# A change to a kernel

A Trainium2 kernel in raw Bass. Each change is traced through the code before it is run; then its result is given, and at the end why.

## The kernel

This version passes the check below. Parts that the changes do not touch are left out, as marked.

~~~python
import concourse.bass as bass
from concourse import mybir
from contextlib import ExitStack
def build_gnn(nc, x, src, dst, src_rows, dst_rows, dst_heads, head_cols, edge_quads, W1, b1, g1, be1, W2, b2, Wu, bu, gn, bn, M1, c1, M2, c2, out):
    f32, bf16, i32, i16 = mybir.dt.float32, mybir.dt.bfloat16, mybir.dt.int32, mybir.dt.int16
    ALU = mybir.AluOpType
    ACT = mybir.ActivationFunctionType
    X = mybir.AxisListType.X
    EPS = 1e-5
    N, F = x.shape
    ED = W1.shape[0] - F
    BLOCKS, BC = src.shape[1], src.shape[2]
    EB = 128 * BC
    UN = 4
    ROUNDS = -(-BLOCKS // UN)
    WIN = 40
# ... lines 17 to 19 left out
    TP = max(t for t in range(1, 129) if N % t == 0)
    T = N // TP
    Q = 4
    CH = 20 if T % 20 == 0 else Q
    CHUNKS = T // CH
    BQ = CH // Q
# ... lines 26 to 30 left out
    NT = -(-N // 128)
    TILES = 79
    T0 = NT - TILES
    GB = 78
# ... lines 35 to 46 stand in the diff
    with ctx:
        def sb(name, shape, dt=f32):
            return ctx.enter_context(nc.sbuf_tensor(name, shape, dt))
        def region(name, size):
            left = [sb(name, [128, size // 4]), 0]
            def view(shape, dt=f32):
                count = 1
                for n in shape[1:]:
                    count *= n
                words = (count * (2 if dt == bf16 else 4) + 3) // 4
                part = left[0][0:shape[0], left[1]:left[1] + words]
                left[1] += words
                assert left[1] <= size // 4, (name, left[1] * 4, size)
                if dt != f32:
                    part = part.bitcast(dt)[:, 0:count]
                if len(shape) > 2:
                    names = "abcd"[:len(shape) - 1]
                    part = part.rearrange(f"p ({' '.join(names)}) -> p {' '.join(names)}",
                                          **{k: n for k, n in zip(names[:-1], shape[1:-1])})
                return part
            def again(keep=0):
                left[1] = keep // 4
            return view, again
        def sem(name):
# ... lines 71 to 76 stand in the diff
        cT = sb("cT", [128, N + GW])
        src_all = sb("src_all", [128, BLOCKS, BC], i16)
        rel_all = sb("rel_all", [128, BLOCKS, BC], bf16)
        base_int = sb("base_int", [1, BLOCKS], i32)
        flag = sb("flag", [1, 1], i32)
        worst = sb("worst", [128, 8])
# ... lines 83 to 88 stand in the diff
        identb = sb("identb", [128, 128], bf16)
        off_i = sb("off_i", [128, NT], i32)
# ... lines 91 to 96 left out
        wu = sb("wu", [128, F])
# ... lines 98 to 104 left out
        rows = sb("rows", [1, 4, F])
        gb = sb("gb", [128, 2, F])
        ones = sb("ones", [1, 128])
        ident = sb("ident", [128, 128])
# ... lines 109 to 112 left out
        stat = sb("stat", [TP, 4, CH])
# ... lines 114 to 118 left out
        XB = T * F * 4
        UPD = XB + 5 * CH * F * 4 + 2 * Q * TP * 4
        SETUP = UPD + Q * F * 4
        room = max(SETUP + 4 * (COLS + 1) + 2 * COLS + 2 + 3 * 4 * KP + 1024, XB + 3 * HS * Q * TP * 4,
                   UPD + Q * F * 4 + GW * T * 2)
        view, again = region("node_buffers", room)
        xs = view([TP, T, F])
        xc = view([TP, CH, F])
        sqc = view([TP, CH, F])
        prow = view([TP, CH, F])
# ... lines 129 to 137 stand in the diff
        iol_i = view([128, 256], i32)
        ioh_i = view([128, 4 * T], i32)
        again(XB)
# ... lines 141 to 145 left out
        PAIR_SLOTS = 4
# ... lines 147 to 152 left out
        again(XB)
        HB = 3
        hid = view([128, HB, HS, Q * TP])
        feat = view([128, 2, Q * TP])
        again()
        cnt = [None] + [view([128, GW * T], bf16) for _ in range(2)]
# ... lines 159 to 166 stand in the diff
        part_i = view([128, KP], i32)
        part_f = view([128, KP])
# ... lines 169 to 171 left out
        again(SETUP)
# ... lines 173 to 176 left out
        view, again = region("edge_buffers", max(3 * F * T * 2, 3 * 4 * BLOCKS * BC + 1024))
        dst_all = view([128, BLOCKS, BC], i32)
        heads = view([128, BLOCKS, BC], i32)
# ... lines 180 to 195 left out
        hparts = view([TP, T, 3, F], bf16)
        ps = ctx.enter_context(nc.psum_tensor("ps", [128, 8, 512], f32))
        zp, tp, mp, ag = ([ps[:, 2 * k + i, :] for i in range(2)] for k in range(4))
        x_t = x.rearrange("(t p) f -> p t f", p=TP)
        out_t = out.rearrange("(t p) f -> p t f", p=TP)
        ptab_t = ptab.rearrange("(t p) f -> p t f", p=TP)
        xtab_t = xtab.rearrange("(t p) f -> p t f", p=TP)
        htab_t = htab.rearrange("(t p) f -> p t f", p=TP)
        def bcast(a, n):
            return a.unsqueeze(2).broadcast_to([a.shape[0], a.shape[1], n])
        def per_tile(a, n):
            return a.unsqueeze(1).broadcast_to([a.shape[0], n, a.shape[1]])
        NORM = 15
        def wait(eng, semaphore, value):
            if not isinstance(value, int) or value > 0:
                eng.wait_ge(semaphore, value)
# ... lines 212 to 222 left out
        RSTD = 12
        def rstd_step(v, k, total, y, t, result=None):
            if k == 0:
                return v.tensor_scalar(total, total, 1.0 / F, EPS, ALU.mult, ALU.add)
            if k == 1:
                return v.tensor_scalar(t.bitcast(i32), total.bitcast(i32), 1, None, ALU.logical_shift_right)
            if k == 2:
                return v.tensor_scalar(y.bitcast(i32), t.bitcast(i32), -1.0, float(0x5F3759DF), ALU.mult, ALU.add)
            if k % 3 == 0:
                return v.scalar_tensor_tensor(t, y, -0.5, y, ALU.mult, ALU.mult)
            if k % 3 == 1:
                return v.tensor_tensor(t, t, total, ALU.mult)
            return v.scalar_tensor_tensor(y if result is None or k + 1 < RSTD else result, t, 1.5, y, ALU.add, ALU.mult)
        def rstd(v, total, y, t, step, base):
            for k in range(RSTD):
                if k:
                    v.wait_ge(step, base + k)
                rstd_step(v, k, total, y, t).then_inc(step, 1)
            v.wait_ge(step, base + RSTD)
# ... lines 242 to 253 left out
        s_base = sem("block_bases_ready")
        s_test = sem("test_steps")
# ... lines 256 to 263 left out
        s_iota = sem("iota_ready")
# ... lines 265 to 267 left out
        s_wt = sem("worst_transposed")
# ... lines 269 to 283 left out
        with nc.Block() as block:
            @block.sync
            def _(sp):
# ... lines 287 to 337 left out
                sp.wait_ge(s_pst, 16 * CHUNKS)
                sp.wait_ge(s_pz, 16)
            @block.gpsimd
            def _(pool):
                pool.iota(iot[:, :], [[1, 128]], base=0, channel_multiplier=-1).then_inc(s_iota, 1)
                pool.iota(wint[:, :], [[1, WIN]], base=0, channel_multiplier=0).then_inc(s_iota, 1)
                pool.iota(number_i[:, :], [[0, 1]], base=0, channel_multiplier=1).then_inc(s_iota, 1)
                pool.iota(iol_i[:, :].rearrange("p (k e) -> p k e", e=2), [[1, 128], [0, 2]], base=0,
                          channel_multiplier=0).then_inc(s_iota, 1)
                pool.iota(ioh_i[:, 0:2 * T].rearrange("p (k e) -> p k e", e=2), [[1, T], [0, 2]], base=1,
# ... lines 348 to 353 stand in the diff
                    if k == 0:
                        pool.wait_ge(s_pl, 16 * g + 16)
                        pool.wait_ge(s_pz, 16)
                        return pool.tensor_copy(source, part_i[:, :])
                    if k == 1:
                        return pool.tensor_scalar(part_f[:, :], source, 1.0 / TP, -(TP - 1) / 2 / TP, ALU.mult, ALU.add)
# ... lines 360 to 380 left out
            def _(v):
# ... lines 382 to 384 left out
                v.memset(ones[:, :], 1.0).then_inc(s_const, 1)
                v.memset(hpad[:, :, 0:F], 0.0).then_inc(s_const, 1)
# ... lines 387 to 393 stand in the diff
                v.tensor_copy(winf[:, :], wint[:, :]).then_inc(s_const, 1)
                v.tensor_copy(iol[:, :, :].rearrange("p k e -> p (k e)"), iol_i[:, :]).then_inc(s_const, 1)
                v.tensor_copy(ioh[:, :, :].rearrange("p k e -> p (k e)"), ioh_i[:, :]).then_inc(s_const, 1)
                v.tensor_scalar(shift[:, :], number_i[:, :], 64.0, float(T + 1), ALU.is_ge, ALU.mult).then_inc(s_const, 1)
                def chunk(g):
                    v.wait_ge(s_x[g], 16)
                    xg = xs[:, g * CH:(g + 1) * CH, :]
                    v.tensor_reduce(stat[:, 0, :], xg, X, ALU.add).then_inc(s_norm, 1)
                    wait(v, s_norm, NORM * g + 1)
                    v.tensor_scalar(stat[:, 1, :], stat[:, 0, :], 1.0 / F, None, ALU.mult).then_inc(s_norm, 1)
# ... lines 404 to 435 left out
                def offsets():
                    v.wait_ge(s_dst, 16)
                    v.wait_ge(s_head, 16)
                    v.tensor_tensor(relc[:, :], columns_of(dst_all), columns_of(heads), ALU.subtract).then_inc(s_relc, 1)
                    v.wait_ge(s_relc, 1)
                    v.tensor_reduce(worst[:, 1:2], relc[:, :], X, ALU.max).then_inc(s_test, 1)
                def bases():
                    v.tensor_copy(base_int[:, :], heads[0:1, :, 0]).then_inc(s_base, 1)
                    v.tensor_tensor(rel_all[:, :, :], dst_all[:, :, :], bcast(heads[:, :, 0], BC),
# ... lines 445 to 451 stand in the diff
                    v.wait_ge(s_headk, 16)
                    v.tensor_copy(key_cnt[:, :], zp[1][0:125, 0:HEAD * KC]).then_inc(s_hk, 1)
                    for w in range(HEAD):
                        v.tensor_scalar(node[:, w, :], head_k[:, :], float(w), None, ALU.add).then_inc(s_hk, 1)
                    v.wait_ge(s_hk, 1 + HEAD)
                    v.tensor_scalar(node_hi[:, :, :], node[:, :, :], 1.0 / 128, -63.5 / 128, ALU.mult, ALU.add).then_inc(s_hk, 1)
                    v.wait_ge(s_hk, 2 + HEAD)
                    v.tensor_scalar(node_hi[:, :, :], node_hi[:, :, :], float(3 << 22), float(3 << 22),
                                    ALU.add, ALU.subtract).then_inc(s_hk, 1)
# ... lines 461 to 501 left out
                v.tensor_reduce(worst[:, 4:5], deg[:, :], X, ALU.max).then_inc(s_test, 1)
                v.wait_ge(s_tot, 1)
# ... lines 504 to 519 stand in the diff
            @block.scalar
            def _(a):
                def square(g):
                    wait(a, s_cen, 2 * g + 1)
                    a.activation(sqc[:, :, :], xc[:, :, :], ACT.Square).then_inc(s_sqd, 1)
                def relu(g):
                    wait(a, s_cen, 2 * g + 2)
                    wait(a, s_tr, BQ * g)
                    a.activation(hpad[:, :, F:2 * F], xc[:, :, :], ACT.Relu).then_inc(s_pad, 1)
# ... lines 529 to 559 left out
            def _(pe):
# ... lines 561 to 587 left out
                def chunk(g):
                    wait(pe, s_pad, g + 1)
                    turn(g, 0)
                    for q in range(BQ):
# ... lines 592 to 597 left out
                        for t in range(Q):
                            mm = pe.matmul(mp[q % 2][0:TP, t * F:(t + 1) * F], cols[F:2 * F, q % 2, t * TP:(t + 1) * TP],
# ... lines 600 to 606 left out
                for i in range(4 + BQ, HEAD * KC // HQ):
# ... lines 608 to 610 left out
                pe.matmul(ag[1][:, 0:NT], tri[:, :], deg[:, :], start=True, stop=False)
                pe.matmul(zp[0][:, 0:2 * F], ones[:, :], rows[:, 2:4, :].rearrange("o k f -> o (k f)"),
# ... lines 613 to 620 stand in the diff
                in_offset=bass.IndirectOffsetOnAxis(ap=idx[:, half, j, c:c + 1], axis=0)).then_inc(done, 16)
        def gather(pool, table, half, j, done):
            for c in range(BC):
                gather_column(pool, table, half, j, c, done)
        def edge_products(pe, j, o=None):
            o = zp[0] if o is None else o
            for k in range(QUADS):
                mm = pe.matmul(o[:, k * 4 * F:(k + 1) * 4 * F], ea[:, j, k, :], w1e[:, :], start=True, stop=True)
            return mm
        def transposes(pe, j, o=None):
            o = tp[0] if o is None else o
            for k in range(PAIRS):
                mm = pe.transpose(o[:, k * 128:(k + 1) * 128],
# ... lines 634 to 653 left out
        def one_hot(v, j, rel, of=None):
# ... lines 655 to 678 left out
        DB = 2 * UN
# ... lines 680 to 692 left out
        def flagged(eng):
            return eng.value_load(flag[0:1, 0:1], min_val=0, max_val=1)
# ... lines 695 to 706 left out
        g_mt = sem("l0_messages_by_feature")
# ... lines 708 to 711 left out
        g_even = sem("l0_even_sums_added")
        g_add = sem("l0_sums_added")
# ... lines 714 to 735 left out
        NORMED, TURN, HID, SECOND, FEAT, BACK, MSG, HOT, WSUM, WADD = 6, 8, 9, 10, 11, 12, 13, 12, 14, 15
        EARLY = 1
        AHEAD = 4
        def units_at(e, j, lag):
            at = e * DB + j - lag
            return range(units_before(at), units_before(at + 1))
        def tile_at(e, j, lag):
            at = e * DB + j - lag
            return tile_step.index(at) if at in tile_step else None
        def whole_round(e, j, back):
# ... lines 746 to 751 stand in the diff
                def step(e, j):
                    s, n = lagged(e, j, 0)
                    if there(n):
                        wait(sp, g_ep, n - UN + 1)
                        load_edges(sp, n, s, g_ea[s])
                    for u in units_at(e, j, STORE):
# ... lines 758 to 763 stand in the diff
                        sp.wait_ge(c_st[k], 16 * sum(u % STAGES == k for u in range(UNITS)))
            @block.gpsimd
            def _(pool):
# ... lines 767 to 785 left out
            def _(pe):
# ... lines 787 to 811 left out
                def step(e, j):
# ... lines 813 to 830 left out
                    if there(n):
                        wait(pe, g_mt, n + 1)
                        wait(pe, g_msg, n)
                        back_transposes(pe, (j - BACK) % 2).then_inc(g_bt, 1)
# ... lines 835 to 840 stand in the diff
                        second_products(pe, s).then_inc(g_m, 1)
                    for u in units[1:2]:
                        pairs(u, 1)
                    b = tile_at(e, j, KEYS_TURN)
                    if b is not None:
                        turn_keys(b)
                with pe.If(flagged(pe) == 0):
                    for j in range(EARLY):
                        edges(0, j)
                    rounds(step, WSUM)
            @block.scalar
            def _(a):
                def squares(e, j):
                    half, q = whole_round(e, j, 1)
                    if in_rounds(q):
                        wait(a, g_z, min(q * UN + UN, BLOCKS) if isinstance(q, int) else q * UN + UN)
                        wait(a, g_red, q)
                        a.activation(sq[:, :, :, :].rearrange("p j c f -> p (j c f)"),
                                     zb[:, half, :, :, :].rearrange("p j c f -> p (j c f)"), ACT.Square).then_inc(g_sq, 1)
# ... lines 860 to 871 left out
                def step(e, j):
# ... lines 873 to 891 left out
                    if there(n):
# ... lines 893 to 898 stand in the diff
                    b = tile_at(e, j, KEYS_TURN)
                    if b is not None:
                        copy_keys(b)
                with a.If(flagged(a) == 0):
                    for q in range(2):
                        indices_of_round(a, q, q).then_inc(g_idx, 1)
                    rounds(step, MSG)
            @block.vector
            def _(v):
                def squares_summed(e, j):
                    _, q = whole_round(e, j, 1)
                    if in_rounds(q):
                        wait(v, g_sq, q + 1)
                        wait(v, g_n, q * UN)
                        v.tensor_reduce(st[:, 0, :], sq[:, :, :, :].rearrange("p j c f -> p (j c) f"), X,
                                        ALU.add).then_inc(g_red, 1)
                def chain(e, j, k):
                    _, q = whole_round(e, j, 1)
# ... lines 917 to 959 left out
                def count_hots(u):
                    b, at = u // GPS, slice(u % GPS * GP, (u % GPS + 1) * GP)
# ... lines 962 to 967 left out
                def step(e, j):
# ... lines 969 to 971 left out
                        mask(b)
# ... lines 973 to 978 stand in the diff
                        z_ready(e, j)
# ... lines 980 to 995 left out
                        normalised(e, j)
# ... lines 997 to 1002 stand in the diff
                    v.tensor_copy(high_numbers, ioh[:, :, 0]).then_inc(g_num, 1)
                    rounds(step, WADD)
        def general(layer, table):
# ... lines 1006 to 1101 left out
            with nc.Block() as block:
                @block.sync
                def _(sp):
                    with sp.If(flagged(sp) != 0):
                        sync(sp)
                @block.gpsimd
                def _(pool):
                    with pool.If(flagged(pool) != 0):
                        gpsimd(pool)
                @block.tensor
                def _(pe):
                    with pe.If(flagged(pe) != 0):
                        tensor(pe)
                @block.scalar
                def _(a):
                    with a.If(flagged(a) != 0):
                        scalar(a)
                @block.vector
                def _(v):
# ... lines 1121 to 1143 stand in the diff
        u_dst = sem("gathered_targets_loaded")
# ... lines 1145 to 1301 stand in the diff
        k_oh = sem("l1_one_hot_ready")
        k_sum = sem("l1_window_summed")
# ... lines 1304 to 1318 left out
            def _(pool):
                with pool.If(flagged(pool) == 0):
                    for n in range(GB):
                        wait(pool, k_idx, n + 1)
                        wait(pool, k_sum, n - UN + 1)
                        wait_alone(pool, "gpsimd")
                        gather(pool, htab, 0, n % UN, g_gat[n % UN])
            @block.sync
            def _(sp):
                with sp.If(flagged(sp) == 0):
                    for d in range(1, TILES):
                        wait(sp, d_sum, d - 2)
                        load_counts(sp, d)
            @block.scalar
            def _(a):
                def index(n):
                    wait(a, k_sum, n - UN + 1)
                    indices(a, n, 0, n % UN).then_inc(k_idx, 1)
                def raw_sums(d):
                    wait(a, d_sum, d + 1)
                    wait(a, d_turn, d)
                    a.activation(raw[:, :], wide[d % 2], ACT.Copy).then_inc(d_raw, 1)
                with a.If(flagged(a) == 0):
                    for n in range(UN):
                        index(n)
                    for d in range(TILES):
                        raw_sums(d)
                        if d + UN < GB:
                            index(d + UN)
# ... lines 1348 to 1460 left out
            def _(a):
                def relu(b):
                    wait(a, e_p, b + 1 - HB)
                    for h in range(HS):
                        wait(a, e_h, HS * b + h + 1)
                        a.activation(hid[:, b % HB, h, :], hp[b % 2][h], ACT.Relu, bias=c1col[:, h:h + 1]).then_inc(e_r, 1)
                def features(b):
                    wait(a, e_p, b + 1)
                    wait(a, e_o, b - 1)
                    a.activation(feat[:, b % 2, :], byf[b % 2], ACT.Identity, bias=c2col[:, :]).then_inc(e_f, 1)
                relu(0)
                for b in range(BATCHES):
                    if b + 1 < BATCHES:
                        relu(b + 1)
                    features(b)
            @block.vector
            def _(v):
                def up(b):
                    v.tensor_copy(cT[F:2 * F, nodes(b)], cT[0:F, nodes(b)]).then_inc(e_up, 1)
                def result(b):
                    xb = xs[:, b * Q:(b + 1) * Q, :]
                    wait(v, e_ld[b * Q // CH], 16)
                    wait(v, e_o, b + 1)
                    v.tensor_tensor(xb, xb, op[b % 2].rearrange("p (t f) -> p t f", t=Q), ALU.add).then_inc(e_x, 1)
                up(0)
                v.tensor_tensor(twin[:, :], ident[:, 0:F], ident[:, F:2 * F], ALU.add).then_inc(e_two, 1)
                up(1)
                for b in range(BATCHES):
                    if b + 2 < BATCHES:
                        up(b + 2)
                    result(b)
            @block.sync
            def _(sp):
                for g in range(CHUNKS):
                    sp.dma_start(xs[:, g * CH:(g + 1) * CH, :], xtab_t[:, g * CH:(g + 1) * CH, :]).then_inc(e_ld[g], 16)
                for b in range(BATCHES):
                    wait(sp, e_x, b + 1)
                    sp.dma_start(out_t[:, b * Q:(b + 1) * Q, :], xs[:, b * Q:(b + 1) * Q, :]).then_inc(e_st, 16)
                sp.wait_ge(e_st, 16 * BATCHES)
# ... lines 1500 to 1532 left out
~~~

## The check

Each version is built for the chip and then run in the instruction-level simulator with its race detector on. The run must end, and the outputs must be finite and agree with the reference within bounds. A version can fail by a data race, a semaphore race, a deadlock, NaN or inf, wrong values, a read of memory that it has not written, or a refusal by the build. The simulator fills memory that was never written with NaN and refuses most reads of bytes that still belong to an earlier tile.

## Change 1, to the kernel above

~~~diff
--- before.py
+++ after.py
@@ -35,12 +35,16 @@
     RATE = (13, 8)
     HEAD = 8
     HQ = 20
+    UC = 10
+    PARTS = T // UC
+    FIRST_FREE = [45 + 39 * k for k in range(PARTS - 1)]
     KC = COLS // 125
     KP = COLS // CHUNKS
     GP = 8
     GPS = 64 // GP
     GW = 128
     assert EB == 8 * 128 and COLS == 125 * KC and (HEAD * KC) % HQ == 0 and COLS % CHUNKS == 0 and GB <= BLOCKS and GB % 2 == 0
+    assert T % UC == 0 and UC % 2 == 0 and FIRST_FREE[-1] < BLOCKS
     assert CHUNKS == BQ and NT <= 98 and 4 * T <= 512 and (BLOCKS - 1) * BC < COLS <= BLOCKS * BC
     assert BC % 4 == 0 and T % CH == 0 and CH % Q == 0 and F == 64 and ED == 32 and TP * Q <= 512
     ctx = ExitStack()
@@ -71,6 +75,7 @@
             return ctx.enter_context(nc.semaphore(name))
         ptab = nc.dram_tensor("layer0_rows", (N, F), f32, kind="Internal").ap()
         htab = nc.dram_tensor("layer1_rows", (N, F), f32, kind="Internal").ap()
+        hptab = nc.dram_tensor("layer1_parts", (TP, T, 3 * F), bf16, kind="Internal").ap()
         xtab = nc.dram_tensor("residual_rows", (N, F), f32, kind="Internal").ap()
         ktab = nc.dram_tensor("source_keys", (E + SLOTS,), f32, kind="Internal").ap()
         ctab = nc.dram_tensor("stored_counts", (TILES, 128, GW * T), bf16, kind="Internal").ap()
@@ -83,6 +88,8 @@
         worst_row = sb("worst_row", [1, 1])
         number_i = sb("number_i", [128, 1], i32)
         shift = sb("shift", [128, 1])
+        limits = sb("limits", [128, PARTS - 1], i32)
+        ahead = sb("ahead", [128, PARTS - 1])
         one_col = sb("one_col", [128, 1], bf16)
         iol = sb("iol", [128, 128, 2], bf16)
         ioh = sb("ioh", [128, 2 * T, 2], bf16)
@@ -129,9 +136,6 @@
         cols = view([128, 2, Q * TP])
         hpad = view([TP, CH, 2 * F])
         b1q = view([1, Q, F])
-        again(XB + 3 * CH * F * 4 + 2 * Q * TP * 4)
-        upd = view([TP, CH, F])
-        rest = view([TP, CH, F])
         again(XB)
         iot = view([128, 128], i32)
         wint = view([128, WIN], i32)
@@ -159,8 +163,15 @@
         raw = view([128, 3 * F])
         again(room - GW * T * 2)
         cnt[0] = view([128, GW * T], bf16)
-        again(UPD)
-        buq = view([1, Q, F])
+        again()
+        xu = view([TP, UC, F])
+        upd = view([TP, UC, F])
+        xuc = view([TP, UC, F])
+        xsq = view([TP, UC, F])
+        hrow = view([TP, UC, F])
+        rest = view([TP, UC, F])
+        staged_parts = view([TP, UC, 3, F], bf16)
+        buq = view([1, UC // 2, F])
         again(SETUP)
         dst_n1 = view([128, COLS + 1], i32)
         relc = view([128, COLS], bf16)
@@ -348,6 +359,7 @@
                           channel_multiplier=0).then_inc(s_iota, 1)
                 pool.iota(ioh_i[:, 2 * T:4 * T].rearrange("p (k e) -> p k e", e=2), [[1, T], [0, 2]], base=T + 2,
                           channel_multiplier=0).then_inc(s_iota, 1)
+                pool.iota(limits[:, :], [[UC * TP, PARTS - 1]], base=UC * TP, channel_multiplier=0).then_inc(s_iota, 1)
                 pool.memset(part_f[:, :], 0.0).then_inc(s_key, 1)
                 def key_step(g, k):
                     source = part_i[:, :].bitcast(f32)
@@ -387,7 +399,7 @@
                 v.memset(cT[:, N:N + GW], 0.0).then_inc(s_const, 1)
                 v.memset(onesm[:, :], 1.0).then_inc(s_const, 1)
                 v.memset(one_col[:, :], 1.0).then_inc(s_const, 1)
-                v.wait_ge(s_iota, 6)
+                v.wait_ge(s_iota, 7)
                 v.tensor_scalar(ident[:, :], iot[:, :], 0.0, None, ALU.is_equal).then_inc(s_const, 1)
                 v.tensor_scalar(identb[:, :], iot[:, :], 0.0, None, ALU.is_equal).then_inc(s_const, 1)
                 v.tensor_scalar(tri[:, :], iot[:, :], 0.0, None, ALU.is_gt).then_inc(s_const, 1)
@@ -445,7 +457,10 @@
                                     ALU.subtract).then_inc(s_base, 1)
                     v.tensor_scalar(worst[:, 2:3], heads[:, GB, 0:1], -1.0, float(T0 * 128),
                                     ALU.mult, ALU.add).then_inc(s_test, 1)
-                    v.wait_ge(s_base, 2)
+                    v.tensor_tensor(ahead[:, :], limits[:, :], heads[:, FIRST_FREE[0]:FIRST_FREE[-1] + 1:39, 0],
+                                    ALU.subtract).then_inc(s_base, 1)
+                    v.wait_ge(s_base, 3)
+                    v.tensor_reduce(worst[:, 5:6], ahead[:, :], X, ALU.max).then_inc(s_test, 1)
                     v.tensor_reduce(worst[:, 3:4], columns_of(rel_all[:, :, :]), X, ALU.max).then_inc(s_test, 1)
                 def column_keys():
                     v.wait_ge(s_cnt, HEAD)
@@ -504,16 +519,16 @@
                 v.tensor_copy(tcol[0:NT, :], zp[1][0:NT, 0:1]).then_inc(s_deg, 1)
                 v.wait_ge(s_deg, 2)
                 v.tensor_scalar(carry[:, :], tri[0:NT, 0:NT], tcol[0:NT, :], None, ALU.mult).then_inc(s_deg, 1)
-                v.wait_ge(s_test, 6)
+                v.wait_ge(s_test, 7)
                 for k, least in ((1, HEAD), (3, WIN), (4, SLOTS + 1)):
                     v.tensor_scalar(worst[:, k:k + 1], worst[:, k:k + 1], 1.0 - least, None, ALU.add).then_inc(s_test, 1)
-                v.wait_ge(s_test, 9)
-                v.tensor_reduce(worst[:, 5:6], worst[:, 0:5], X, ALU.max).then_inc(s_test, 1)
+                v.wait_ge(s_test, 10)
+                v.tensor_reduce(worst[:, 6:7], worst[:, 0:6], X, ALU.max).then_inc(s_test, 1)
                 v.wait_ge(s_tot, 2)
                 v.tensor_copy(off_i[:, :], ag[1][:, 0:NT]).then_inc(s_deg, 1)
                 v.wait_ge(s_wt, 1)
                 v.tensor_reduce(worst_row[:, :], ag[0][0:1, 0:128], X, ALU.max).then_inc(s_test, 1)
-                v.wait_ge(s_test, 11)
+                v.wait_ge(s_test, 12)
                 v.tensor_scalar(flag[:, :], worst_row[:, :], 0.0, None, ALU.is_gt).then_inc(s_test, 1)
                 v.wait_ge(s_bp, 1)
                 v.tensor_copy(gb[:, :, :], zp[0][:, 0:2 * F].rearrange("p (k f) -> p k f", k=2)).then_inc(s_dstep, 1)
@@ -613,8 +628,8 @@
                           start=True, stop=True).then_inc(s_bp, 1)
                 pe.wait_ge(s_deg, 3)
                 pe.matmul(ag[1][:, 0:NT], onesm[0:NT, :], carry[:, :], start=False, stop=True).then_inc(s_tot, 1)
-                pe.wait_ge(s_test, 10)
-                pe.transpose(ag[0][0:1, 0:128], worst[:, 5:6], ident[:, :]).then_inc(s_wt, 1)
+                pe.wait_ge(s_test, 11)
+                pe.transpose(ag[0][0:1, 0:128], worst[:, 6:7], ident[:, :]).then_inc(s_wt, 1)
         def gather_column(pool, table, half, j, c, done):
             pool.indirect_dma_start(
                 out=gat[:, j, c, :], out_offset=None, in_=table[:, :],
@@ -746,6 +761,159 @@
             return (j // UN - back) % 2, 2 * e + j // UN - back
         def in_rounds(q):
             return not isinstance(q, int) or 0 <= q < ROUNDS
+        u_bias = sem("update_bias_repeated")
+        u_ld = sem("update_x_loaded")
+        u_u = sem("update_products")
+        u_s = sem("update_ready")
+        u_v = sem("update_vector_steps")
+        u_c = sem("update_centred")
+        u_q = sem("update_squared")
+        u_h = sem("layer1_h_ready")
+        u_hi = sem("h_high_part")
+        u_left = sem("h_rest")
+        u_mid = sem("h_middle_part")
+        u_low = sem("h_low_part")
+        u_x = sem("residual_steps")
+        u_st = sem("layer1_rows_stored")
+        u_xst = sem("residual_stored")
+        u_pst = sem("layer1_parts_stored")
+        u_t = sem("layer1_transposed")
+        u_cp = sem("layer1_columns_copied")
+        HALF_U = UC // 2
+        PAIRS_U = [range(0, 3), range(3, HALF_U)]
+        upd_bank = mp[0]
+        UPDATE_PIECES = 26
+        UPDATE_BANK = (0, 2, 22, 24)
+        BEGIN = [FIRST_FREE[k] + WADD for k in range(PARTS - 1)]
+        assert BEGIN[-1] + UPDATE_PIECES <= BLOCKS + MSG and 39 > UPDATE_PIECES
+        def rows_at(k):
+            return slice(k * UC, (k + 1) * UC)
+        def parts_at(k):
+            return staged_parts[:, :, :, :] if k < PARTS - 1 else hparts[:, rows_at(k), :, :]
+        def update_at(e, j):
+            at = e * DB + j
+            k = sum(b <= at for b in BEGIN) - 1
+            return k, at - BEGIN[k] if k >= 0 else UPDATE_PIECES
+        def update_sync(sp, k, i):
+            if i == 0:
+                wait(sp, u_xst, 16 * k)
+                sp.dma_start(xu[:, :, :], x_t[:, rows_at(k), :]).then_inc(u_ld, 16)
+            elif i == 14:
+                wait(sp, u_x, 3 * k + 3)
+                sp.dma_start(xtab_t[:, rows_at(k), :], xu[:, :, :]).then_inc(u_xst, 16)
+            elif i == 22:
+                wait(sp, u_h, k + 1)
+                sp.dma_start(htab_t[:, rows_at(k), :], hrow[:, :, :]).then_inc(u_st, 16)
+            elif i == 25 and k < PARTS - 1:
+                wait(sp, u_mid, k + 1)
+                wait(sp, u_low, k + 1)
+                sp.dma_start(hptab[:, rows_at(k), :], staged_parts[:, :, :, :].rearrange("p t k f -> p t (k f)")).then_inc(u_pst, 16)
+        def update_tensor(pe, k, i):
+            if i in (0, 2):
+                half = i // 2
+                if half == 0:
+                    wait(pe, u_cp, 4 * k)
+                wait(pe, u_bias, 1)
+                wait(pe, u_s, 2 * k + half)
+                pe.matmul(upd_bank[0:TP, 0:HALF_U * F], ones[:, 0:TP], buq[:, :, :].rearrange("o t f -> o (t f)"),
+                          start=True, stop=False)
+                for t in range(HALF_U):
+                    at = (k * UC + half * HALF_U + t) * TP
+                    mm = pe.matmul(upd_bank[0:TP, t * F:(t + 1) * F], cT[:, at:at + TP], wu[:, :],
+                                   start=False, stop=(t == HALF_U - 1))
+                mm.then_inc(u_u, 1)
+            elif i in (22, 24):
+                half = (i - 22) // 2
+                wait(pe, u_h, k + 1)
+                wait(pe, u_s, 2 * k + 2)
+                wait(pe, u_cp, 4 * k + 2 * half)
+                for m, q in enumerate(PAIRS_U[half]):
+                    two = hrow[:, 2 * q:2 * q + 2, :].rearrange("p o f -> p (o f)")
+                    mm = pe.transpose(upd_bank[:, m * TP:(m + 1) * TP], two, ident[0:TP, 0:TP])
+                mm.then_inc(u_t, 1)
+        def update_scalar(a, k, i):
+            if i in (0, 2):
+                half = i // 2
+                wait(a, u_u, 2 * k + half + 1)
+                wait(a, u_c, 2 * k)
+                a.activation(upd[:, half * HALF_U:(half + 1) * HALF_U, :],
+                             upd_bank[0:TP, 0:HALF_U * F].rearrange("p (t f) -> p t f", f=F), ACT.Silu).then_inc(u_s, 1)
+            elif i in (6, 16):
+                wait(a, u_c, 2 * k + i // 10 + 1)
+                a.activation(xsq[:, :, :], xuc[:, :, :], ACT.Square).then_inc(u_q, 1)
+            elif i == 21:
+                wait(a, u_v, k * (2 * NORM + 2) + 2 * NORM + 2)
+                wait(a, u_st, 16 * k)
+                wait(a, u_t, 2 * k)
+                wait(a, u_left, k)
+                wait(a, u_pst, 16 * k)
+                a.activation(hrow[:, :, :], xuc[:, :, :], ACT.Relu).then_inc(u_h, 1)
+                wait(a, u_h, k + 1)
+                a.activation(parts_at(k)[:, :, 0, :], hrow[:, :, :], ACT.Copy).then_inc(u_hi, 1)
+            elif i == 23:
+                wait(a, u_left, k + 1)
+                a.activation(parts_at(k)[:, :, 1, :], rest[:, :, :], ACT.Copy).then_inc(u_mid, 1)
+            elif i in (22, 24):
+                half = (i - 22) // 2
+                wait(a, u_t, 2 * k + half + 1)
+                pairs = PAIRS_U[half]
+                first = (k * UC + 2 * pairs[0]) * TP
+                to = cT[0:F, first:first + 2 * len(pairs) * TP].rearrange("f (m o n) -> f m o n", o=2, n=TP)
+                for o in range(2):
+                    a.activation(to[:, :, o, :], upd_bank[o * F:(o + 1) * F, 0:len(pairs) * TP].rearrange("f (m n) -> f m n", n=TP),
+                                 ACT.Copy).then_inc(u_cp, 1)
+        def update_vector(v, k, i):
+            first, second = k * (2 * NORM + 2), k * (2 * NORM + 2) + NORM + 1
+            base = first if i < 14 else second
+            at = i if i < 14 else i - 10
+            of = upd if i < 14 else xu
+            def root(lo, hi):
+                for m in range(lo, hi):
+                    wait(v, u_v, base + 3 + m)
+                    rstd_step(v, m, stat[:, 2, 0:UC], stat[:, 3, 0:UC], stat[:, 0, 0:UC]).then_inc(u_v, 1)
+            if i == 22:
+                wait(v, u_hi, k + 1)
+                wait(v, u_mid, k)
+                wait(v, u_low, k)
+                v.tensor_tensor(rest[:, :, :], hrow[:, :, :], parts_at(k)[:, :, 0, :], ALU.subtract).then_inc(u_left, 1)
+            elif i == 24:
+                wait(v, u_left, k + 1)
+                wait(v, u_mid, k + 1)
+                v.tensor_tensor(parts_at(k)[:, :, 2, :], rest[:, :, :], parts_at(k)[:, :, 1, :], ALU.subtract).then_inc(u_low, 1)
+            elif i == 11:
+                wait(v, u_v, second)
+                v.tensor_tensor(xuc[:, :, :], xuc[:, :, :], per_tile(gb[0:TP, 0, :], UC), ALU.mult).then_inc(u_x, 1)
+            elif i == 12:
+                wait(v, u_x, 3 * k + 1)
+                v.tensor_tensor(xuc[:, :, :], xuc[:, :, :], per_tile(gb[0:TP, 1, :], UC), ALU.add).then_inc(u_x, 1)
+            elif i == 13:
+                wait(v, u_ld, 16 * k + 16)
+                wait(v, u_x, 3 * k + 2)
+                v.tensor_tensor(xu[:, :, :], xu[:, :, :], xuc[:, :, :], ALU.add).then_inc(u_x, 1)
+            elif at == 4:
+                if i == 4:
+                    wait(v, u_s, 2 * k + 2)
+                else:
+                    wait(v, u_x, 3 * k + 3)
+                v.tensor_reduce(stat[:, 0, 0:UC], of[:, :, :], X, ALU.add).then_inc(u_v, 1)
+            elif at == 5:
+                wait(v, u_v, base + 1)
+                v.tensor_scalar(stat[:, 1, 0:UC], stat[:, 0, 0:UC], 1.0 / F, None, ALU.mult).then_inc(u_v, 1)
+                wait(v, u_v, base + 2)
+                wait(v, u_h, k)
+                v.tensor_tensor(xuc[:, :, :], of[:, :, :], bcast(stat[:, 1, 0:UC], F), ALU.subtract).then_inc(u_c, 1)
+            elif at == 7:
+                wait(v, u_q, 2 * k + (i > 14) + 1)
+                v.tensor_reduce(stat[:, 2, 0:UC], xsq[:, :, :], X, ALU.add).then_inc(u_v, 1)
+                root(0, 4)
+            elif at == 8:
+                root(4, 8)
+            elif at == 9:
+                root(8, RSTD)
+            elif at == 10:
+                wait(v, u_v, base + NORM)
+                wait(v, u_c, 2 * k + (i > 14) + 1)
+                v.tensor_tensor(xuc[:, :, :], xuc[:, :, :], bcast(stat[:, 3, 0:UC], F), ALU.mult).then_inc(u_v, 1)
         with nc.Block() as block:
             @block.sync
             def _(sp):
@@ -758,6 +926,9 @@
                         at = u % GPS * 2 * GP * T
                         wait(sp, c_copy, 2 * u + 2)
                         sp.dma_start(ctab[u // GPS, :, at:at + 2 * GP * T], stage[:, u % STAGES, :]).then_inc(c_st[u % STAGES], 16)
+                    k, i = update_at(e, j - 6)
+                    if i < UPDATE_PIECES:
+                        update_sync(sp, k, i)
                 with sp.If(flagged(sp) == 0):
                     rounds(step, STORE + 3)
                     for k in range(STAGES):
@@ -835,6 +1006,16 @@
                     for u in units[1:2]:
                         pairs(u, 0)
                     s, n = lagged(e, j, SECOND)
+                    k, i = update_at(e, j)
+                    if i < UPDATE_PIECES:
+                        if i == 0:
+                            wait(pe, g_add, FIRST_FREE[k])
+                        if i in UPDATE_BANK:
+                            wait(pe, g_mt, n)
+                        update_tensor(pe, k, i)
+                        if i in UPDATE_BANK:
+                            wait(pe, u_s, 2 * k + min(i // 2, 1) + 1)
+                            wait(pe, u_cp, 4 * k + max(i - 20, 0))
                     if there(n):
                         wait(pe, g_h, n + 1)
                         wait(pe, g_mt, n)
@@ -893,6 +1074,9 @@
                         wait(a, g_m, n + 1)
                         wait(a, g_bt, n + 1 - 2)
                         messages_by_feature(a, (j - FEAT) % 2).then_inc(g_mt, 1)
+                    k, i = update_at(e, j)
+                    if i < UPDATE_PIECES:
+                        update_scalar(a, k, i)
                     for u in units[1:2]:
                         staged(u, 0)
                         staged(u, 1)
@@ -973,6 +1157,9 @@
                     for u in units_at(e, j, HOTS):
                         wait(v, g_num, 3)
                         count_hots(u)
+                    k, i = update_at(e, j)
+                    if i < UPDATE_PIECES:
+                        update_vector(v, k, i)
                 def layer_step(e, j):
                     s = j % UN
                     if s != 2:
@@ -997,6 +1184,7 @@
                     else:
                         hots(e, j)
                         sums_added(e, j)
+                v.tensor_copy(buq[:, :, :], per_tile(rows[:, 1, :], HALF_U)).then_inc(u_bias, 1)
                 with v.If(flagged(v) == 0):
                     v.tensor_copy(numbers, winf[:, :]).then_inc(g_num, 1)
                     v.tensor_copy(low_numbers, iol[:, :, 0]).then_inc(g_num, 1)
@@ -1121,23 +1309,6 @@
                     with v.If(flagged(v) != 0):
                         vector(v)
         general(0, ptab)
-        u_u = sem("update_products")
-        u_s = sem("update_ready")
-        u_v = sem("update_vector_steps")
-        u_c = sem("update_centred")
-        u_q = sem("update_squared")
-        u_h = sem("layer1_h_ready")
-        u_hi = sem("h_high_part")
-        u_left = sem("h_rest")
-        u_mid = sem("h_middle_part")
-        u_low = sem("h_low_part")
-        u_x = sem("residual_steps")
-        u_st = sem("layer1_rows_stored")
-        u_xst = sem("residual_stored")
-        u_t = sem("layer1_transposed")
-        u_cp = sem("layer1_columns_copied")
-        def parts_of(g):
-            return hparts[:, g * CH:(g + 1) * CH, :, :]
         d_load = [sem(f"counts_loaded{s}") for s in range(3)]
         def load_counts(sp, d):
             sp.dma_start(cnt[d % 3], ctab[d, :, :]).then_inc(d_load[d % 3], 16)
@@ -1145,157 +1316,59 @@
         u_far = sem("targets_of_tiles_marked")
         rooms = [gat[:, :, :, :].rearrange("p j c f -> p (j c f)"), one_hots[:, :]]
         far = [t[:, 1024:1024 + GB // 2 * BC] for t in rooms]
+        u_back = sem("layer1_parts_back")
         with nc.Block() as block:
-            @block.gpsimd
-            def _(pool):
-                def low_part(g):
-                    wait(pool, u_left, g + 1)
-                    wait(pool, u_mid, g + 1)
-                    pool.tensor_tensor(parts_of(g)[:, :, 2, :], rest[:, :, :], parts_of(g)[:, :, 1, :],
-                                       ALU.subtract).then_inc(u_low, 1)
-                for g in range(CHUNKS):
-                    if g > 1:
-                        low_part(g - 2)
-                low_part(CHUNKS - 2)
-                low_part(CHUNKS - 1)
             @block.tensor
             def _(pe):
-                def update(g):
-                    for q in range(BQ):
-                        wait(pe, u_far, 1)
-                        wait(pe, u_s, BQ * g + max(q - 1, 0))
-                        pe.matmul(mp[q % 2][0:TP, 0:Q * F], ones[:, 0:TP], buq[:, :, :].rearrange("o t f -> o (t f)"),
-                                  start=True, stop=False)
-                        for t in range(Q):
-                            at = (g * CH + q * Q + t) * TP
-                            mm = pe.matmul(mp[q % 2][0:TP, t * F:(t + 1) * F], cT[:, at:at + TP], wu[:, :],
-                                           start=False, stop=(t == Q - 1))
-                        mm.then_inc(u_u, 1)
-                def turn_rows(g):
-                    wait(pe, u_h, g + 1)
-                    for q in range(BQ):
-                        wait(pe, u_cp, 2 * (BQ * g + max(q - 1, 0)))
-                        for k in range(Q // 2):
-                            two = prow[:, q * Q + 2 * k:q * Q + 2 * k + 2, :].rearrange("p o f -> p (o f)")
-                            mm = pe.transpose(tp[q % 2][:, k * TP:(k + 1) * TP], two, ident[0:TP, 0:TP])
-                        mm.then_inc(u_t, 1)
-                update(0)
-                for g in range(CHUNKS):
-                    if g + 1 < CHUNKS:
-                        update(g + 1)
-                    turn_rows(g)
+                with pe.If(flagged(pe) != 0):
+                    for k in range(PARTS - 1):
+                        for i in range(UPDATE_PIECES):
+                            update_tensor(pe, k, i)
+                for i in range(UPDATE_PIECES):
+                    update_tensor(pe, PARTS - 1, i)
             @block.scalar
             def _(a):
-                def silu(g, batches):
-                    for q in batches:
-                        wait(a, u_u, BQ * g + q + 1)
-                        wait(a, u_c, 2 * g - 1)
-                        a.activation(upd[:, q * Q:(q + 1) * Q, :],
-                                     mp[q % 2][0:TP, 0:Q * F].rearrange("p (t f) -> p t f", t=Q),
-                                     ACT.Silu).then_inc(u_s, 1)
-                def square(g, k):
-                    wait(a, u_c, 2 * g + k + 1)
-                    a.activation(sqc[:, :, :], xc[:, :, :], ACT.Square).then_inc(u_q, 1)
-                def high_part(g):
-                    wait(a, u_v, g * (2 * NORM + 2) + 2 * NORM + 2)
-                    wait(a, u_st, 16 * g)
-                    wait(a, u_t, BQ * g)
-                    wait(a, u_left, g)
-                    a.activation(prow[:, :, :], xc[:, :, :], ACT.Relu).then_inc(u_h, 1)
-                    wait(a, u_h, g + 1)
-                    a.activation(parts_of(g)[:, :, 0, :], prow[:, :, :], ACT.Copy).then_inc(u_hi, 1)
-                def copy_rows(g):
-                    for q in range(BQ):
-                        wait(a, u_t, BQ * g + q + 1)
-                        to = cT[0:F, g * (CH * TP) + q * Q * TP:g * (CH * TP) + (q + 1) * Q * TP].rearrange(
-                            "f (k o n) -> f k o n", o=2, n=TP)
-                        for o in range(2):
-                            a.activation(to[:, :, o, :], tp[q % 2][o * F:(o + 1) * F, 0:Q // 2 * TP].rearrange(
-                                "f (k n) -> f k n", n=TP), ACT.Copy).then_inc(u_cp, 1)
-                def middle_part(g):
-                    wait(a, u_left, g + 1)
-                    a.activation(parts_of(g)[:, :, 1, :], rest[:, :, :], ACT.Copy).then_inc(u_mid, 1)
-                silu(0, range(BQ))
-                square(0, 0)
-                for g in range(CHUNKS):
-                    if g + 1 < CHUNKS:
-                        silu(g + 1, range(2))
-                    square(g, 1)
-                    if g + 1 < CHUNKS:
-                        silu(g + 1, range(2, BQ))
-                    if g > 0:
-                        middle_part(g - 1)
-                    high_part(g)
-                    if g + 1 < CHUNKS:
-                        square(g + 1, 0)
-                    copy_rows(g)
-                middle_part(CHUNKS - 1)
+                with a.If(flagged(a) != 0):
+                    for k in range(PARTS - 1):
+                        for i in range(UPDATE_PIECES):
+                            update_scalar(a, k, i)
+                for i in range(UPDATE_PIECES):
+                    update_scalar(a, PARTS - 1, i)
             @block.vector
             def _(v):
-                def mean_of(of, base):
-                    v.tensor_reduce(stat[:, 0, :], of, X, ALU.add).then_inc(u_v, 1)
-                    v.wait_ge(u_v, base + 1)
-                    v.tensor_scalar(stat[:, 1, :], stat[:, 0, :], 1.0 / F, None, ALU.mult).then_inc(u_v, 1)
-                    v.wait_ge(u_v, base + 2)
-                def scale(base, g, k):
-                    v.wait_ge(u_q, 2 * g + k + 1)
-                    v.tensor_reduce(stat[:, 2, :], sqc[:, :, :], X, ALU.add).then_inc(u_v, 1)
-                    v.wait_ge(u_v, base + 3)
-                    rstd(v, stat[:, 2, :], stat[:, 3, :], stat[:, 0, :], u_v, base + 3)
-                    v.wait_ge(u_c, 2 * g + k + 1)
-                    v.tensor_tensor(xc[:, :, :], xc[:, :, :], bcast(stat[:, 3, :], F), ALU.mult).then_inc(u_v, 1)
-                def without_high(g):
-                    wait(v, u_hi, g + 1)
-                    wait(v, u_mid, g)
-                    wait(v, u_low, g)
-                    v.tensor_tensor(rest[:, :, :], prow[:, :, :], parts_of(g)[:, :, 0, :], ALU.subtract).then_inc(u_left, 1)
-                def chunk(g):
-                    first, second = g * (2 * NORM + 2), g * (2 * NORM + 2) + NORM + 1
-                    xg = xs[:, g * CH:(g + 1) * CH, :]
-                    wait(v, u_s, BQ * g + BQ)
-                    mean_of(upd[:, :, :], first)
-                    wait(v, u_h, g)
-                    v.tensor_tensor(xc[:, :, :], upd[:, :, :], bcast(stat[:, 1, :], F), ALU.subtract).then_inc(u_c, 1)
-                    if g > 0:
-                        without_high(g - 1)
-                    scale(first, g, 0)
-                    wait(v, u_v, second)
-                    v.tensor_tensor(xc[:, :, :], xc[:, :, :], per_tile(gb[0:TP, 0, :], CH), ALU.mult).then_inc(u_x, 1)
-                    wait(v, u_x, 3 * g + 1)
-                    v.tensor_tensor(xc[:, :, :], xc[:, :, :], per_tile(gb[0:TP, 1, :], CH), ALU.add).then_inc(u_x, 1)
-                    wait(v, u_x, 3 * g + 2)
-                    v.tensor_tensor(xg, xg, xc[:, :, :], ALU.add).then_inc(u_x, 1)
-                    wait(v, u_x, 3 * g + 3)
-                    mean_of(xg, second)
-                    v.tensor_tensor(xc[:, :, :], xg, bcast(stat[:, 1, :], F), ALU.subtract).then_inc(u_c, 1)
-                    scale(second, g, 1)
-                v.tensor_copy(buq[:, :, :], per_tile(rows[:, 1, :], Q)).then_inc(u_far, 1)
+                with v.If(flagged(v) != 0):
+                    for k in range(PARTS - 1):
+                        for i in range(UPDATE_PIECES):
+                            update_vector(v, k, i)
+                for i in range(UPDATE_PIECES):
+                    update_vector(v, PARTS - 1, i)
                 v.wait_ge(u_dst, 32)
                 for k in range(2):
                     v.tensor_scalar(far[k], far[k].bitcast(i32), float(T0 * 128), float(WIN), ALU.is_ge, ALU.mult).then_inc(u_far, 1)
                 for k in range(2):
                     rel = rel_all[:, k * (GB // 2):(k + 1) * (GB // 2), :]
-                    v.wait_ge(u_far, k + 2)
+                    v.wait_ge(u_far, k + 1)
                     v.tensor_tensor(rel, rel, far[k].rearrange("p (n c) -> p n c", c=BC), ALU.add).then_inc(u_far, 1)
-                for g in range(CHUNKS):
-                    chunk(g)
-                without_high(CHUNKS - 1)
             @block.sync
             def _(sp):
-                with sp.If(flagged(sp) == 0):
-                    load_counts(sp, 0)
+                with sp.If(flagged(sp) != 0):
+                    for k in range(PARTS - 1):
+                        for i in range(UPDATE_PIECES):
+                            update_sync(sp, k, i)
+                update_sync(sp, PARTS - 1, 0)
+                sp.wait_ge(u_pst, 16 * (PARTS - 1))
+                early = slice(0, (PARTS - 1) * UC)
+                sp.dma_start(hparts[:, early, :, :].rearrange("p t k f -> p t (k f)"), hptab[:, early, :]).then_inc(u_back, 16)
                 for k in range(2):
                     sp.dma_start(far[k].bitcast(i32).rearrange("p (n c) -> p n c", c=BC),
                                  dst[:, k * (GB // 2):(k + 1) * (GB // 2), :]).then_inc(u_dst, 16)
-                def chunk(g):
-                    wait(sp, u_x, 3 * g + 3)
-                    sp.dma_start(xtab_t[:, g * CH:(g + 1) * CH, :], xs[:, g * CH:(g + 1) * CH, :]).then_inc(u_xst, 16)
-                    wait(sp, u_h, g + 1)
-                    sp.dma_start(htab_t[:, g * CH:(g + 1) * CH, :], prow[:, :, :]).then_inc(u_st, 16)
-                for g in range(CHUNKS):
-                    chunk(g)
-                sp.wait_ge(u_st, 16 * CHUNKS)
-                sp.wait_ge(u_xst, 16 * CHUNKS)
+                with sp.If(flagged(sp) == 0):
+                    load_counts(sp, 0)
+                for i in range(1, UPDATE_PIECES):
+                    update_sync(sp, PARTS - 1, i)
+                sp.wait_ge(u_st, 16 * PARTS)
+                sp.wait_ge(u_xst, 16 * PARTS)
+                sp.wait_ge(u_back, 16)
                 with sp.If(flagged(sp) == 0):
                     sp.wait_ge(d_load[0], 16)
         k_idx = sem("l1_index_ready")
~~~

### Trace

1. Hunks, in order.
- Constants: UC, PARTS, FIRST_FREE, one assert.
- DRAM `hptab`; SBUF `limits`, `ahead`.
- `node_buffers`: old `upd`, `rest` and `buq` go; eight views start at offset 0.
- Pool: a seventh iota, so `s_iota` reaches 7.
- Vector: `ahead`, `worst[:, 5:6]`, shifted `s_base`/`s_test` counts; the PE transposes `worst[:, 6:7]`.
- Update pieces per engine, on bank `mp[0]` (`ps` bank 4), inserted in the layer 0 steps.
- The update block: early parts only under a nonzero flag, last part always, `hparts` reloaded from `hptab`, and no gpsimd work.

2. Sizes. `CHUNKS == BQ` with CH = 20 gives BQ = 5 and T = 100. With TP = 125, N = 12500 and NT = 98. PARTS = 10, and FIRST_FREE = 45, 84, ..., 357. BLOCKS is not printed. COLS = 3125 would give 391 and fits the asserts. BEGIN = 60, ..., 372; 372 + 26 = 398 <= 391 + 13.

3. Do the new views overwrite live data? Each [125, 10, 64] fp32 view is 2560 B. Six end at 15360, `staged_parts` adds 3840 (19200), and `buq` 1280 (20480). XB = 25600, so everything lies inside `xs`. The old update read `xs` after layer 0, so the old layer 0 left those bytes alone. The new code reloads x from `x_t`, and the last block reloads `xs` from `xtab_t`. `cnt[1]` also starts at 0, but it is loaded only in the later layer 1 block. `cnt[0]` starts at room - 25600, and room is at least 55200 + 1024 + 25600, so it is clear of 20480.

4. Flag counts. `limits` holds 1250, ..., 11250, and the strided `heads` slice 45:358:39 has 9 entries, matching. The vector engine waits for `s_iota` 7 before reading it. `s_base` 3 precedes the reduce of `ahead`. The extra test moves 6 to 7, three adjustments give 10, the reduce 11, `worst_row` 12; every printed wait follows. Columns 0 to 5 feed the maximum, and column 5 has a writer. A positive `ahead` selects the general path, so unsuitable data is diverted.

5. Are the sums of part k complete? With `ahead` <= 0, block FIRST_FREE[k] starts at or beyond the part's end, and so do later windows if targets are sorted. PE piece 0 runs `wait(pe, g_add, FIRST_FREE[k])`. That suffices if `g_add` counts one block each; `sums_added` is left out. At lag 15, block 44 is added at step 59 and PE asks at step 60, so no cycle shows.

6. Bank 4. `second_products` of block n waits `g_mt` n, that is, until the preceding message was read. Piece 0 takes the same wait, writes 320 columns on 125 partitions with one start=True matmul, and then waits `u_s` 2k+1. Piece 2 waits `u_s` 2k+2; piece 22 waits `u_cp` 4k+2, piece 24 waits 4k+4. So the ACT read finishes before the next `second_products`. The Trainium skill, in "PSUM — Partial Sum Buffer", makes start clear the bank's bits for the written quadrants; the following matmuls accumulate onto bias, and no other group is open if `second_products` owns this bank. Its body is left out. Transposes write at most 3 * 125 = 375 columns.

7. Does PE waiting for ACT in the same step deadlock? ACT at step A reads block A-11, whose product PE issued at step A-1; `g_bt` needs back transposes through A-13, also earlier. Printed PE work after the update is second products, `pairs(u, 1)` and `turn_keys`; ACT's matching `staged` and `copy_keys` come after its update. The earlier half of ACT's step is left out; nothing printed closes a cycle.

8. Vector counts, k = 0: reduce 1, mean 2, square sum 3, twelve root steps to 15, scale 16; second half 32. Piece 11 waits 16, and ACT piece 21 waits 32. For k = 4, first = 128, second = 144. For k = 9, 288 and 304. Piece 14 maps to at = 4 and piece 20 to at = 10; 16, 21, 23 and 25 do nothing on vector. ACT and vector alternate: 5 to 6 to 7, 15 to 16 to 17, 20 to 21 to 22 to 23 to 24.

9. Reuse of buffers. `upd` is rewritten after `u_c` 2k. `xuc` is rewritten after `u_h` k. `hrow` waits `u_st`, `u_t` and `u_left`. `rest` waits `u_mid` and `u_low`. `staged_parts` waits `u_pst` 16k. `xu` looks weak: the next load waits only for `u_xst`, while vector still reads `xu` at piece 15. But sync passed `u_h` k+1 at piece 22 before that load, and `u_h` follows `u_v` 32(k+1), which follows `u_c` 2k+2. The load is ordered.

10. `stat`: row 1 is rewritten in the second half after piece 10 waited `u_c` 2k+1. Row 3 is rewritten after the scaling's count. Same-engine dependencies each carry a wait.

11. cT. Piece 22 copies write `cT[0:F]` at columns k*1250 on, six tiles, then four; the matmuls that read them have ended through `u_u` and `u_s`. Four `u_cp` increments per part match. Later window sums stay at later columns.

12. Sync runs pieces at `j - 6`. Piece 25 of part 8 is at step 397, so sync needs step 403. Its `rounds(step, STORE + 3)` is unchanged, and STORE and `rounds` are left out. If too short, `u_pst` would stop below 144 and the next block would hang. Nothing printed shows that it is. Waiting steps behind ACT and vector by six cannot starve the loads already issued.

13. The update block. On the zero flag, nine parts are done; sync loads x for part 9 after `u_xst` 144, waits `u_pst` 144, and loads `hparts` rows 0 to 89 while ACT and vector write rows 90 to 99. These are disjoint, and the `hptab` writes have landed. The "DMA: Bandwidth & Descriptors" page of the Trainium skill asks for the full completion count between such DMAs; the wait gives it. On a nonzero flag the same pieces run serially per engine with the same waits. `u_bias` is raised outside the If, so both paths have it. `u_far` now starts at 0, so waits k+1 match the two marks. Final waits of 160, 160 and 16 cover all stores.

14. Operand legality: gpsimd's low part moved to vector on SBUF operands starting at partition 0; PE writes only PSUM; 2-byte outputs go to SBUF. Semaphores grow by four and SBUF by two tiny tensors; totals cannot be formed.

15. Weighing: no printed line gives a fault. The riskiest new access is the sharing of bank 4 with the message products, closed by `wait(pe, g_mt, n)` and the trailing `u_s`/`u_cp` waits. The residual doubt is the length of sync's rounds (a hang) and the unseen ACT order. The forecast is a pass.

Verdict before the run: it passes the check (chance of passing: 72 in 100).

### Result

The version passed the check. It also gave the right result on a Trainium2 chip.

## Why change 1 passed

A near version failed with a data race:

~~~text
PsumBankConflict: PSUM bank conflict (core 0): DVE READ(ps) and the earlier PE WRITE(ps) both use PSUM bank 6, partitions 0-31, and nothing orders them: the earlier instruction is PE instruction #2135 and engine DVE is only synchronized with PE instructions through #2100.
Prior Instruction I-16953 :  PE Matmult out=[dt.float32@ps_set+3424:[[4096, 125], [1, 64]]] in=[dt.float32@wu_set:[[64, 128], [1, 64]], dt.float32@cT_set+500:[[12628, 128], [1, 125]]] start_tensor_calc=False stop_tensor_calc=True tile_size=(128, 128) tile_position=(0, 0)  update:S[update_products]++1
[cut]
~~~

From that version to this one (the hunks that bear on the fault; one other is left out):

~~~diff
--- before.py
+++ after.py
@@ -782,6 +782,7 @@
         HALF_U = UC // 2
         PAIRS_U = [range(0, 3), range(3, HALF_U)]
-        upd_bank = ps[:, 6, 96:512]
+        upd_bank = mp[0]
         UPDATE_PIECES = 26
+        UPDATE_BANK = (0, 2, 22, 24)
         BEGIN = [FIRST_FREE[k] + WADD for k in range(PARTS - 1)]
         assert BEGIN[-1] + UPDATE_PIECES <= BLOCKS + MSG and 39 > UPDATE_PIECES
@@ -832,5 +833,5 @@
                 mm.then_inc(u_t, 1)
         def update_scalar(a, k, i):
-            if i in (1, 3):
+            if i in (0, 2):
                 half = i // 2
                 wait(a, u_u, 2 * k + half + 1)
@@ -850,9 +851,9 @@
                 wait(a, u_h, k + 1)
                 a.activation(parts_at(k)[:, :, 0, :], hrow[:, :, :], ACT.Copy).then_inc(u_hi, 1)
-            elif i in (23, 25):
-                half = (i - 23) // 2
-                if half == 0:
-                    wait(a, u_left, k + 1)
-                    a.activation(parts_at(k)[:, :, 1, :], rest[:, :, :], ACT.Copy).then_inc(u_mid, 1)
+            elif i == 23:
+                wait(a, u_left, k + 1)
+                a.activation(parts_at(k)[:, :, 1, :], rest[:, :, :], ACT.Copy).then_inc(u_mid, 1)
+            elif i in (22, 24):
+                half = (i - 22) // 2
                 wait(a, u_t, 2 * k + half + 1)
                 pairs = PAIRS_U[half]
@@ -1006,4 +1007,14 @@
                         pairs(u, 0)
                     s, n = lagged(e, j, SECOND)
+                    k, i = update_at(e, j)
+                    if i < UPDATE_PIECES:
+                        if i == 0:
+                            wait(pe, g_add, FIRST_FREE[k])
+                        if i in UPDATE_BANK:
+                            wait(pe, g_mt, n)
+                        update_tensor(pe, k, i)
+                        if i in UPDATE_BANK:
+                            wait(pe, u_s, 2 * k + min(i // 2, 1) + 1)
+                            wait(pe, u_cp, 4 * k + max(i - 20, 0))
                     if there(n):
                         wait(pe, g_h, n + 1)
@@ -1015,9 +1026,4 @@
                     if b is not None:
                         turn_keys(b)
-                    k, i = update_at(e, j)
-                    if i < UPDATE_PIECES:
-                        if i == 0:
-                            wait(pe, g_add, FIRST_FREE[k])
-                        update_tensor(pe, k, i)
                 with pe.If(flagged(pe) == 0):
                     for j in range(EARLY):
@@ -1069,4 +1075,7 @@
                         wait(a, g_bt, n + 1 - 2)
                         messages_by_feature(a, (j - FEAT) % 2).then_inc(g_mt, 1)
+                    k, i = update_at(e, j)
+                    if i < UPDATE_PIECES:
+                        update_scalar(a, k, i)
                     for u in units[1:2]:
                         staged(u, 0)
@@ -1075,7 +1084,4 @@
                     if b is not None:
                         copy_keys(b)
-                    k, i = update_at(e, j)
-                    if i < UPDATE_PIECES:
-                        update_scalar(a, k, i)
                 with a.If(flagged(a) == 0):
                     for q in range(2):
~~~

The place that could most easily break is the PSUM bank lent to the update. In the near version `upd_bank = ps[:, 6, 96:512]` is bank 6, which `ps[:, 2 * k + i, :]` also makes `ag[0]`. The message shows a vector read of bank 6 that nothing orders after an update product: DVE knows PE only through #2100, and the write is #2135. The disjoint columns do not help, since the PSUM page makes the unit bank × quadrant, not address. The vector read is likely the window-sum read of the layer 0 loop; the message does not name it and its line is left out.

This version takes `upd_bank = mp[0]`, bank 4, whose visible users are PE and ACT. Before each use PE runs `wait(pe, g_mt, n)`, so ACT has read the last message. After it, `wait(pe, u_s, 2 * k + min(i // 2, 1) + 1)` and `wait(pe, u_cp, 4 * k + max(i - 20, 0))` hold PE until ACT has emptied the bank: for part 0, `u_s` 1 and 2, then `u_cp` 2 and 4. ACT does its half in the same step, pieces 0, 2, 22, 24, so PE's wait is met before its next message product. The rule comes from the message and the PSUM page.

The trace in hindsight. The forecast was right. Step 6 decided it, naming the lent bank and the waits on both sides; step 7 covers the matching ACT order. Step 8 holds in "For k = 4, first = 128, second = 144", since 2 * NORM + 2 = 32 and NORM + 1 = 16. Steps 5, 6, 7 and 12 rested on left-out lines: `sums_added`, the body of `second_products`, ACT's earlier half, and `rounds` with STORE. The pass, in the simulator and on the chip, settles those doubts for this input: the rounds are long enough for `u_pst`, and no cycle closes. The nonzero-flag path is likely not run.

To carry over. When work is slipped into a pipelined loop and borrows a PSUM bank, list every engine that touches that whole bank, not just the columns, and find a wait before the first borrowed write and one after the last read of it.
